# Q/K split buffers, packed max-row transfer and tail work moved to GpSimd, with a retimed schedule, in a fused attention and FFN kernel

A Trainium2 kernel in raw Bass, reviewed for correctness before it was run.

## The reference

~~~python
import numpy as np
import jax
import jax.numpy as jnp
def _softmax(x, axis=-1):
    return jax.nn.softmax(x, axis=axis)
def _gelu(x):
    return jax.nn.gelu(x, approximate=True)
def _silu(x):
    return jax.nn.silu(x)
def _sigmoid(x):
    return jax.nn.sigmoid(x)
def _layernorm(x, axis=-1, eps=1e-05):
    m = jnp.mean(x, axis=axis, keepdims=True)
    v = jnp.var(x, axis=axis, keepdims=True)
    return (x - m) / jnp.sqrt(v + eps)
def _scatter_add(tgt, idx, src, axis=0):
    return tgt.at[idx].add(src)
def _segment_sum(src, seg, n):
    return jax.ops.segment_sum(src, seg, n)
kernel_name = 'mk_sandwich_d1_jaxref_r4_8cb6d6'
def setup_inputs(seed: int=0):
    np.random.seed(seed)
    _w = jnp.asarray
    def _L0_attn_setup():
        import jax, jax.numpy as jnp
        import numpy as np
        B, S, H, NH, MRP = (4, 256, 256, 16, 64)
        DK = H // NH
        VOCAB = 2 * MRP + 1
        def _rel_idx(seq_len):
            r = jnp.arange(seq_len)
            dist = r[None, :] - r[:, None]
            return jnp.clip(dist, -MRP, MRP) + MRP
        key = jax.random.key(seed)
        ks = jax.random.split(key, 12)
        sc = 1.0 / np.sqrt(H)
        inp = {'x': jax.random.normal(ks[0], (B, S, H), jnp.float32), 'mask': jnp.ones((B, S), jnp.int32), 'Wq': jax.random.normal(ks[1], (H, H), jnp.float32) * sc, 'bq': jnp.zeros((H,), jnp.float32), 'Wk': jax.random.normal(ks[2], (H, H), jnp.float32) * sc, 'bk': jnp.zeros((H,), jnp.float32), 'Wv': jax.random.normal(ks[3], (H, H), jnp.float32) * sc, 'bv': jnp.zeros((H,), jnp.float32), 'Wo': jax.random.normal(ks[4], (H, H), jnp.float32) * sc, 'bo': jnp.zeros((H,), jnp.float32), 'embK': jax.random.normal(ks[5], (VOCAB, DK), jnp.float32), 'embV': jax.random.normal(ks[6], (VOCAB, DK), jnp.float32)}
        return inp
    _L0_attn_in = _L0_attn_setup()
    def _L0_ffn_setup():
        import jax, jax.numpy as jnp
        import numpy as np
        THRESH_FACTOR = 0.7
        def ternary_quantize(w):
            delta = THRESH_FACTOR * jnp.mean(jnp.abs(w))
            return jnp.where(w > delta, 1.0, jnp.where(w < -delta, -1.0, 0.0)).astype(w.dtype)
        key = jax.random.key(seed)
        k1, k2, k3 = jax.random.split(key, 3)
        B, S, D_IN, D_OUT = (8, 1024, 256, 256)
        inp = {'input': jax.random.normal(k1, (B, S, D_IN), dtype=jnp.float32), 'weight': jax.random.normal(k2, (D_OUT, D_IN), dtype=jnp.float32) * (1.0 / np.sqrt(D_IN)), 'alpha': jnp.ones((1,), dtype=jnp.float32), 'bias': jax.random.normal(k3, (D_OUT,), dtype=jnp.float32) * (1.0 / np.sqrt(D_IN))}
        return inp
    _L0_ffn_in = _L0_ffn_setup()
    _d = {'L0_attn_x': _L0_attn_in['x'], 'L0_attn_mask': _L0_attn_in['mask'], 'L0_attn_Wq': _L0_attn_in['Wq'], 'L0_attn_bq': _L0_attn_in['bq'], 'L0_attn_Wk': _L0_attn_in['Wk'], 'L0_attn_bk': _L0_attn_in['bk'], 'L0_attn_Wv': _L0_attn_in['Wv'], 'L0_attn_bv': _L0_attn_in['bv'], 'L0_attn_Wo': _L0_attn_in['Wo'], 'L0_attn_bo': _L0_attn_in['bo'], 'L0_attn_embK': _L0_attn_in['embK'], 'L0_attn_embV': _L0_attn_in['embV'], 'L0_ffn_weight': _L0_ffn_in['weight'], 'L0_ffn_alpha': _L0_ffn_in['alpha'], 'L0_ffn_bias': _L0_ffn_in['bias']}
    _x0 = _d['L0_attn_x']
    _d['L0_attn_x'] = jax.random.normal(jax.random.fold_in(jax.random.key(seed), 1), (8, 1024, 256), dtype=_x0.dtype)
    del _x0
    return _d
def reference(L0_attn_x, L0_attn_mask, L0_attn_Wq, L0_attn_bq, L0_attn_Wk, L0_attn_bk, L0_attn_Wv, L0_attn_bv, L0_attn_Wo, L0_attn_bo, L0_attn_embK, L0_attn_embV, L0_ffn_weight, L0_ffn_alpha, L0_ffn_bias):
    def _L0_attn_ref(x, mask, Wq, bq, Wk, bk, Wv, bv, Wo, bo, embK, embV):
        import jax, jax.numpy as jnp
        import numpy as np
        B, S, H, NH, MRP = (4, 256, 256, 16, 64)
        DK = H // NH
        VOCAB = 2 * MRP + 1
        def _rel_idx(seq_len):
            r = jnp.arange(seq_len)
            dist = r[None, :] - r[:, None]
            return jnp.clip(dist, -MRP, MRP) + MRP
        nb, seq_len, _ = x.shape
        idx = _rel_idx(seq_len)
        rk = embK[idx]
        rv = embV[idx]
        def proj(W, b):
            return (x @ W.T + b).reshape(nb, seq_len, NH, DK).transpose(0, 2, 1, 3)
        q = proj(Wq, bq)
        k = proj(Wk, bk)
        v = proj(Wv, bv)
        logits = jnp.einsum('bhqd,bhkd->bhqk', q, k) + jnp.einsum('bhqd,qkd->bhqk', q, rk)
        w = jax.nn.softmax(logits, axis=-1)
        out = jnp.einsum('bhqk,bhkd->bhqd', w, v) + jnp.einsum('bhqk,qkd->bhqd', w, rv)
        out = out.transpose(0, 2, 1, 3).reshape(nb, seq_len, NH * DK)
        return out @ Wo.T + bo
    def _L0_ffn_ref(input, weight, alpha, bias):
        import jax, jax.numpy as jnp
        import numpy as np
        THRESH_FACTOR = 0.7
        def ternary_quantize(w):
            delta = THRESH_FACTOR * jnp.mean(jnp.abs(w))
            return jnp.where(w > delta, 1.0, jnp.where(w < -delta, -1.0, 0.0)).astype(w.dtype)
        w_ternary = ternary_quantize(weight)
        w_eff = w_ternary * alpha
        out = jnp.einsum('bsd,od->bso', input, w_eff) + bias
        return out
    x = L0_attn_x
    x = x + _layernorm(_L0_attn_ref(_layernorm(x, axis=-1), L0_attn_mask, L0_attn_Wq, L0_attn_bq, L0_attn_Wk, L0_attn_bk, L0_attn_Wv, L0_attn_bv, L0_attn_Wo, L0_attn_bo, L0_attn_embK, L0_attn_embV), axis=-1)
    x = x + _layernorm(_L0_ffn_ref(_layernorm(x, axis=-1), L0_ffn_weight, L0_ffn_alpha, L0_ffn_bias), axis=-1)
    return x
_drawn_inputs = setup_inputs
def setup_inputs(seed=0):
    import zlib
    import numpy as np
    out = dict(_drawn_inputs(seed))
    spreads = {'L0_attn_bq': (0.0, 0.1),
     'L0_attn_bk': (0.0, 0.8),
     'L0_attn_bv': (0.0, 0.1),
     'L0_attn_bo': (0.0, 0.1)}
    factors = {'L0_ffn_bias': 8.0}
    for name, (base, spread) in spreads.items():
        noise = np.random.default_rng([zlib.crc32(name.encode()), seed]).standard_normal(out[name].shape)
        drawn = base * np.exp(spread * noise) if base else spread * noise
        out[name] = jnp.asarray(drawn.astype(out[name].dtype))
    for name, factor in factors.items():
        out[name] = (out[name] * factor).astype(out[name].dtype)
    return out
~~~

## The kernel before

This version passed the check below.

Parts that the change does not touch are left out, as marked.

~~~python
from contextlib import ExitStack
import numpy as np
import concourse.bass as bass
from concourse import mybir
F32 = mybir.dt.float32
BF16 = mybir.dt.bfloat16
I32 = mybir.dt.int32
ALU = mybir.AluOpType
ACT = mybir.ActivationFunctionType
AX = mybir.AxisListType
P = 128
B, S, H = 8, 1024, 256
NH, D, MRP = 16, 16, 64
VOCAB = 2 * MRP + 1
T = S // P
G = 2
HG = NH // G
STEPS = B * G * T
QPARTS = (0, 0, 0, 1, 1, 2)
KPARTS = (1, 0, 2, 0, 1, 0)
NB = len(QPARTS)
SPLIT = NB * D
FAR = SPLIT + 3
ROWS = FAR + 2
QDROWS = SPLIT + 6
CHUNK = 2
NCHUNK = T // CHUNK
CT = CHUNK * P
WIN = 2 * P
HALF = P // 2
FW, GW = P, HALF
PW = FW + GW
VW = D + 1
QG = 8
NQG = P // QG
NEAR = 3 * P
EXT = P + WIN - 1
EPS = 1e-5
LOWEST = -3.0e38
QRING, BRING, VRING = 4, 3, 3
# ... lines 41 to 46 left out
class Queue:
    def __init__(self, done):
        self.items, self.done, self.seen = [], done, {}
    def wait(self, after):
        for sem, value in after:
            if self.seen.get(sem, 0) < value:
                self.seen[sem] = value
                self.items.append(lambda e, s=sem.handle, v=value: e.wait_ge(s, v))
    def do(self, f, after=(), signal=True):
        self.wait(after)
        if signal:
            tok = self.done.up(1)
# ... lines 59 to 61 left out
        return None
    def dma(self, out, in_, sem, after=()):
        self.wait(after)
        tok = sem.up(16)
        self.items.append(lambda e: e.dma_start(out, in_).then_inc(sem.handle, 16))
# ... lines 67 to 88 left out
def build(nc, a, out):
    ctx = ExitStack()
    with ctx:
        def sb(name, shape, dt=F32):
            return ctx.enter_context(nc.sbuf_tensor(name, shape, dt))
        def ps(name, cols):
            return ctx.enter_context(nc.psum_tensor(name, [P, cols], F32))
        def sem(name):
            return Sem(ctx.enter_context(nc.semaphore(name)))
# ... lines 98 to 109 left out
        farw = sb("farw", [P, 2, HG])
        partmask = sb("partmask", [SPLIT, 3])
        embk6 = sb("embk6", [SPLIT, VOCAB])
        bandtab = [sb(f"bandtab{i}", [SPLIT, PW], BF16) for i in range(2)]
        reltab = sb("reltab", [P, WIN, D])
        relbase = sb("relbase", [P, 2, D])
        small = sb("small", [P, 8])
        ks = [sb(f"ks{i}", [ROWS, HG, S], BF16) for i in range(2)]
        qs = [sb(f"qs{i}", [ROWS, 2, HG, P], BF16) for i in range(QRING)]
        ql, qr = ([q_[:, side] for q_ in qs] for side in range(2))
        vl = [sb(f"vl{i}", [P, T, HG, VW]) for i in range(VRING)]
        vr = [sb(f"vr{i}", [P, T, HG, VW]) for i in range(VRING)]
# ... lines 122 to 128 left out
        negmax = [sb(f"negmax{i}", [P, HG]) for i in range(2)]
        nm = sb("nm", [HG, 2, P], BF16)
        relout = sb("relout", [P, 2, 512])
        oT = sb("oT", [P, 2, 2, P])
        rsum = sb("rsum", [P, HG])
        attn = sb("attn", [P, T, H])
        xc = sb("xc", [P, CHUNK, H])
        xnT = sb("xnT", [P, 2, CT])
        qf = sb("qf", [P, G, CT])
        qres = sb("qres", [P, G, CT])
        qp = [sb(f"qp{i}", [P, G, CT], BF16) for i in range(3)]
        fp = sb("fp", [2 * HG, 3, G, CT], BF16)
        rowsT = sb("rowsT", [P, 2, P])
        vb_raw = rowsT[:].rearrange("p i t -> p (i t)")
        ybuf = sb("ybuf", [P, H])
        x1 = [sb(f"x1_{i}", [P, H]) for i in range(2)]
        zbuf = [sb(f"zbuf{i}", [P, H]) for i in range(2)]
        stats = [sb(f"stats{i}", [P, CHUNK, 6]) for i in range(4)]
        mv = [sb(f"mv{i}", [P, CHUNK, 2]) for i in range(4)]
        rs = [sb(f"rs{i}", [P, 4, CHUNK]) for i in range(4)]
        qd = [nc.dram_tensor(f"qd{i}", [G, QDROWS, HG, S], BF16).ap() for i in range(2)]
        kd = [nc.dram_tensor(f"kd{i}", [G, SPLIT, HG, S], BF16).ap() for i in range(2)]
        BROW = HALF + PW + P
        bs = [nc.dram_tensor(f"bs{i}", [HG, P, BROW], F32) for i in range(2)]
        nmd = [nc.dram_tensor(f"nmd{i}", [HG, 2, P], BF16) for i in range(2)]
        PE = Queue(sem("pe_done"))
        DVE = Queue(sem("dve_done"))
        ACTQ = Queue(sem("act_done"))
        POOL = Queue(sem("pool_done"))
        SP = Queue(sem("sp_done"))
        s_const, s_table, s_zero, s_x = sem("s_const"), sem("s_table"), sem("s_zero"), sem("s_x")
        s_x0 = [sem(f"s_x0_{c}") for c in range(NCHUNK)]
        s_chunk = {w: [[sem(f"s_{w}{i}_{c}") for c in range(NCHUNK)] for i in range(2)] for w in ("qd", "far", "kd")}
        s_ks = [[sem(f"s_ks{i}_{c}") for c in range(NCHUNK)] for i in range(2)]
        s_q = [sem(f"s_q{i}") for i in range(QRING)]
        s_nmw, s_nm = [sem(f"s_nmw{i}") for i in range(2)], [sem(f"s_nm{i}") for i in range(2)]
        s_bw, s_br = [sem(f"s_bw{i}") for i in range(2)], [sem(f"s_br{i}") for i in range(BRING)]
        s_xt, s_out = [sem(f"s_xt{i}") for i in range(2)], [sem(f"s_out{i}") for i in range(2)]
        cleared = POOL.do(lambda e: e.memset(band[0][:, 0:2, :], 0.0))
        xrow = a["x"].rearrange("(b c i p) h -> b c p i h", b=B, c=NCHUNK, i=CHUNK)
        x0_loaded = [SP.dma(attn[:, 0:CHUNK, :], xrow[0, 0], s_x0[0])]
        for t_, n in ((ident, "ident"), (wq, "WqT"), (wk, "WkT"), (wv, "WvT"), (bq, "bq"), (bk, "bk"),
                      (headmask, "headmask"), (kfar, "kfar")):
            src = a[n].rearrange("(i p) o -> p i o", p=P) if n.startswith("W") else a[n]
            SP.dma(t_[:], src, s_const)
        SP.dma(vb_raw, a["bv"].partition_broadcast(P), s_const)
        consts = SP.dma(vbase[:], a["efarV"].partition_broadcast(P), s_const)
        for c in range(1, NCHUNK):
            x0_loaded.append(SP.dma(attn[:, c * CHUNK:(c + 1) * CHUNK, :], xrow[0, c], s_x0[c]))
        for t_, n in ((wf, "WfT"), (wo, "WoT"), (relmask, "relmask"), (relsum, "relsum"), (partmask, "partmask"),
                      (embk6, "embk6")):
            src = a[n].rearrange("(i p) o -> p i o", p=P) if n.startswith("W") else a[n]
            POOL.dma(t_[:], src, s_table)
        for t_, n in ((bo, "bo"), (bf, "bf"), (alpha, "alpha"), (relbase, "relbase")):
            POOL.dma(t_[:], a[n].partition_broadcast(P), s_table)
        ext = a["extV"]
        tables = POOL.dma(reltab[:].rearrange("p n d -> p (n d)"), bass.AP(ext.tensor, 0, [[D, P], [1, WIN * D]]), s_table)
        for i in range(2):
            zeroed = [SP.dma(bs[i].ap().rearrange("h p c -> p h c"),
                             band[0][:].rearrange("p h c -> p (h c)")[:, 0:BROW].rearrange("p (h c) -> p h c", h=1)
                             .broadcast_to([P, HG, BROW]), s_zero, [cleared])]
        ones = ybuf[:, 0:P]
        ones_set = POOL.do(lambda e: e.memset(ones, 1.0))
        cleared = []
        for t_ in vl + vr:
            DVE.do(lambda e, t_=t_: e.memset(t_[:, :, :, D:VW], 1.0))
        for t_ in ks:
            DVE.do(lambda e, t_=t_: e.memset(t_[SPLIT:ROWS, :, :], 1.0))
        v_ones = DVE.do(lambda e: e.memset(oacc[:], 0.0))
        vbase_ready = None
        for i in range(2):
            vbase_ready = POOL.do(lambda e, i=i: e.tensor_tensor(vbase[:, i, :], vbase[:, i, :], vb_raw, ALU.add),
                                  [consts])
        for i in range(2):
            farw_ready = DVE.do(lambda e, i=i: e.tensor_scalar(farw[:, i, :], headmask[:], kfar[:, i:i + 1], None,
                                                               ALU.mult), [consts])
        bank = {"n": 0, "free": [v_ones, v_ones]}
        def small_bank():
# ... lines 207 to 212 left out
        used = {"rowsT": [vbase_ready], "y": []}
        def make_tables():
            PE.wait([tables])
            for i, (n0, n1) in enumerate(((0, HALF + P), (HALF + P, WIN))):
                tok["reltab",] = POOL.do(lambda e, i=i, n0=n0, n1=n1: e.tensor_tensor(
# ... lines 218 to 249 left out
            for i in range(2):
                DVE.do(lambda e, i=i: e.tensor_scalar(above[:], wf[:, i, :], small[:, 1:2], None, ALU.is_gt), [prev])
                prev = DVE.do(lambda e, i=i: e.tensor_scalar(below[:], wf[:, i, :], small[:, 2:3], None, ALU.is_lt), [prev])
                prev = DVE.do(lambda e, i=i: e.tensor_tensor(above[:], above[:], below[:], ALU.subtract), [prev])
                tok["wf",] = prev = DVE.do(lambda e, i=i: e.tensor_scalar(wf[:, i, :], above[:], alpha[:, 0:1], None, ALU.mult), [prev])
        ln_used = [[] for _ in range(4)]
        def inv_std(k, srcs, after):
            n = len(srcs)
            r = rs[k]
            for i, s_ in enumerate(srcs):
                prev = DVE.do(lambda e, s_=s_, i=i: e.bn_stats(stats[k][:, i, :], s_), after + ln_used[k])
            for i in range(n):
                prev = DVE.do(lambda e, i=i: e.bn_aggr(mv[k][:, i, :], stats[k][:, i, :]), [prev])
            prev = DVE.do(lambda e: e.tensor_scalar(r[:, 0, 0:n], mv[k][:, 0:n, 1], EPS, None, ALU.add), [prev])
            v, h_, y, w_ = (r[:, j, 0:n] for j in range(4))
            POOL.do(lambda e: e.tensor_scalar(h_, v, -0.5, None, ALU.mult), [prev])
            prev = POOL.do(lambda e: e.tensor_scalar(y.bitcast(I32), v.bitcast(I32), -0.5, float(0x5f3759df),
                                                     ALU.mult, ALU.add))
            for _ in range(3):
                prev = POOL.do(lambda e: e.tensor_tensor(w_, y, y, ALU.mult), [prev])
                prev = POOL.do(lambda e: e.tensor_tensor(w_, w_, h_, ALU.mult), [prev])
                prev = POOL.do(lambda e: e.tensor_scalar(w_, w_, 1.5, None, ALU.add), [prev])
                prev = POOL.do(lambda e: e.tensor_tensor(y, y, w_, ALU.mult), [prev])
            return prev
        def normed(q, k, i, dst, src, after):
            tok = q.do(lambda e: e.tensor_scalar(dst, src, mv[k][:, i, 0:1], rs[k][:, 2, i:i + 1],
                                                 ALU.subtract, ALU.mult), after)
            ln_used[k] = [tok]
            return tok
        st = {"xc": [], "xnT": [], "qf": [], "qp": [], "fp": [], "qres": []}
        q_loaded, k_loaded, v_written, v_read = {}, {}, {}, {}
        chunk_written = {}
        def prep(b, c):
            buf = b % 2
            loc = {}
            helper = DVE if b == 0 else POOL
            xs = xc[:] if b else attn[:, c * CHUNK:(c + 1) * CHUNK, :]
            lnset = 0 if b else c
            def load_x():
                loc["x"] = SP.dma(xc[:], xrow[b, c], s_x, st["xc"])
            def normalise():
                loc["rs"] = inv_std(lnset, [xs[:, i, :] for i in range(CHUNK)], [loc["x"] if b else x0_loaded[c]])
            def normalised():
                for i in range(CHUNK):
                    loc["xn"] = normed(helper, lnset, i, xs[:, i, :], xs[:, i, :], [loc["rs"]])
            def transpose_x():
                i_, m, free = small_bank()
                for ih in range(2):
                    for i in range(CHUNK):
                        tr = PE.do(lambda e, ih=ih, i=i, m=m: e.matmul(
                            m[:, ih * CT + i * P:ih * CT + (i + 1) * P], xs[:, i, ih * P:(ih + 1) * P], ident[:],
                            start=True, stop=True, is_transpose=True), [loc["xn"], free, consts])
                st["xc"] = [tr]
                loc["xnT"] = ACTQ.do(lambda e, m=m: e.activation(xnT[:].rearrange("p i t -> p (i t)"), m[:, 0:2 * CT],
                                                                ACT.Copy), [tr] + st["xnT"])
                freed(i_, loc["xnT"])
            def project(w, bias):
                i_, m, free = small_bank()
                for g in range(G):
                    for ih in range(2):
                        mm = PE.do(lambda e, g=g, ih=ih, m=m: e.matmul(
                            m[:, g * CT:(g + 1) * CT], w[:, ih, g * P:(g + 1) * P], xnT[:, ih, :],
                            start=ih == 0, stop=ih == 1), [loc["xnT"], free], signal=ih == 1)
                for g in range(G):
                    for dst, used in ((qf, st["qf"]), (qp[0], st["qp"])):
                        ev = ACTQ.do(lambda e, g=g, m=m, dst=dst: e.activation(
                            dst[:, g, :], m[:, g * CT:(g + 1) * CT], ACT.Identity, bias=bias[:, g:g + 1]), [mm] + used)
                freed(i_, ev)
                prev = helper.do(lambda e: e.tensor_tensor(qres[:], qf[:], qp[0][:], ALU.subtract), [ev] + st["qres"])
                st["qf"] = [prev]
                prev = helper.do(lambda e: e.tensor_copy(qp[1][:], qres[:]), [prev] + st["qp"])
                prev = helper.do(lambda e: e.tensor_tensor(qp[2][:], qres[:], qp[1][:], ALU.subtract), [prev])
                st["qres"] = [prev]
                loc["split"] = prev
                return ev
            def write(parts, dram, rows, name):
                s_ = s_chunk[name][buf][c]
                for k in range(3):
                    at_ = [r for r in range(NB) if parts[r] == k]
                    step = at_[1] - at_[0] if len(at_) > 1 else 1
                    for g in range(G):
                        w_ = SP.dma(bass.AP(dram[buf].tensor, (g * rows + at_[0] * D) * HG * S + c * CT,
                                            [[S, P], [step * D * HG * S, len(at_)], [1, CT]]),
                                    qp[k][:, g:g + 1, :].broadcast_to([P, len(at_), CT]), s_,
                                    [loc["split"]] + chunk_reads(b - 2))
                st["qp"] = [w_]
                chunk_written.setdefault((b, c), []).append(w_)
            def project_q():
                loc["q"] = project(wq, bq)
            def write_q():
                write(QPARTS, qd, QDROWS, "qd")
            def far_rows():
                i_, m, free = small_bank()
                mm = PE.do(lambda e, m=m: e.matmul(m[0:2 * HG, 0:G * CT], farw[:].rearrange("p a h -> p (a h)"),
                                                   qf[:].rearrange("p g t -> p (g t)"), start=True, stop=True),
                           [loc["q"], farw_ready, free])
                st["qf"] = st["qf"] + [mm]
                fv = qres[0:2 * HG, :, :]
                mv_ = m[0:2 * HG, 0:G * CT].rearrange("p (g t) -> p g t", g=G)
                cp = DVE.do(lambda e: e.tensor_copy(fp[:, 0], mv_), [mm] + st["fp"])
                ev = DVE.do(lambda e: e.tensor_tensor(fv, mv_, fp[:, 0], ALU.subtract), [cp] + st["qres"])
                freed(i_, ev)
                cp = helper.do(lambda e: e.tensor_copy(fp[:, 1], fv), [ev])
                loc["far"] = helper.do(lambda e: e.tensor_tensor(fp[:, 2], fv, fp[:, 1], ALU.subtract), [cp])
                st["qres"] = [loc["far"]]
            def write_far():
                for g in range(G):
                    w_ = SP.dma(bass.AP(qd[buf].tensor, (g * QDROWS + SPLIT) * HG * S + c * CT,
                                        [[S, 2 * HG], [2 * HG * S, 3], [1, CT]]), fp[:, :, g, :],
                                s_chunk["far"][buf][c], [loc["far"]] + chunk_reads(b - 2))
                st["fp"] = [w_]
                chunk_written[b, c].append(w_)
            def project_k():
                project(wk, bk)
            def write_k():
                write(KPARTS, kd, SPLIT, "kd")
            def project_v():
                i_, m, free = small_bank()
                for i in range(CHUNK):
                    for ih in range(2):
                        mm = PE.do(lambda e, i=i, ih=ih, m=m: e.matmul(
                            m[:, i * H:(i + 1) * H], xnT[:, ih, i * P:(i + 1) * P], wv[:, ih, :],
                            start=ih == 0, stop=ih == 1), [loc["xnT"], free], signal=ih == 1)
                for side, ring in enumerate((vl, vr)):
                    for g in range(G):
                        n = b * G + g
                        ev = DVE.do(lambda e, side=side, ring=ring, g=g, n=n, m=m: e.tensor_tensor(
                            ring[n % VRING][:, c * CHUNK:(c + 1) * CHUNK, :, 0:D].rearrange("p i h d -> p i h d"),
                            m[:, 0:CHUNK * H].rearrange("p (i g h d) -> p g i h d", i=CHUNK, g=G, h=HG)[:, g],
                            vbase[:, side:side + 1, g * P:(g + 1) * P].rearrange("p a (h d) -> p a h d", h=HG)
                            .broadcast_to([P, CHUNK, HG, D]), ALU.add),
                            [mm, vbase_ready] + v_read.get(n - VRING, []))
                        v_written[n] = [ev]
                freed(i_, ev)
            def xnT_free_after_v():
                project_v()
                xnT_free()
            def xnT_free():
                st["xnT"] = [(PE.done, PE.done.value)]
            if b == 0:
                return [(c - 90, normalise), (c - 86, normalised)] + [(c * 10 - 80 + i, f) for i, f in enumerate(
                    (transpose_x, project_q, far_rows, write_q, project_k, xnT_free_after_v, write_far, write_k))]
            return [(-7, load_x), (-5, normalise), (-2, normalised), (0, transpose_x), (1, project_q), (2, project_v),
                    (3, far_rows), (4, write_q), (4, project_k), (4, xnT_free), (5, write_far), (7, write_k)]
        def chunk_reads(b):
            if b < 0:
                return []
            return [q_loaded[s] for s in range(b * G * T, (b + 1) * G * T)][-QRING:] + \
                   [k_loaded[b * G + g, c] for g in range(G) for c in range(NCHUNK)]
        def get(*key):
            return [tok[key]] if key in tok else []
        def load_k(n):
            b, g = divmod(n, G)
            for c in range(NCHUNK):
                k_loaded[n, c] = SP.dma(ks[n % 2][0:SPLIT, :, c * CT:(c + 1) * CT], kd[b % 2][g, :, :, c * CT:(c + 1) * CT],
                                        s_ks[n % 2][c], chunk_written[b, c] + [v_ones] + get("st_done", (n - 1) * T - 1))
        def load_q(s):
            n, t = divmod(s, T)
            b, g = divmod(n, G)
            i = s % QRING
            after = chunk_written[b, t // CHUNK] + get("st_done", s - QRING)
            src = qd[b % 2][g]
            for side in range(2):
                SP.dma(qs[i][0:SPLIT, side], src[0:SPLIT, :, t * P:(t + 1) * P], s_q[i], after)
                q_loaded[s] = SP.dma(qs[i][SPLIT:FAR, side],
                                     bass.AP(src.tensor, src.offset + (SPLIT + side) * HG * S + t * P,
                                             [[2 * HG * S, 3], [S, HG], [1, P]]), s_q[i], after)
        def band_raw(s, pair):
            i = s % QRING
            i_, m, free = small_bank()
            for j in range(2):
                h = 2 * pair + j
                for half in range(2):
                    mm = PE.do(lambda e, h=h, j=j, half=half, m=m: e.matmul(
# ... lines 424 to 429 left out
            tok["praw", s] = ev
        def band_write(s):
            k = s % 2
            for half, c0 in ((0, HALF), (1, P)):
# ... lines 434 to 445 left out
        def row_max(s, h):
# ... lines 447 to 451 left out
            for c, key, length, side in score_pieces(t):
                after = [q_loaded[s]] + kin + get("max", u - 1, c // 512)
                last = c + length in (512, S)
                if side == "C":
                    for half, q_ in ((0, qr[i]), (1, ql[i])):
                        r = slice(HALF * half, HALF * (half + 1))
                        mm = PE.do(lambda e, r=r, q_=q_, c=c, key=key, length=length: e.matmul(
                            scores[r, c:c + length], q_[0:FAR, h, r], k[0:FAR, h, key:key + length],
                            start=True, stop=True), after, signal=last and half == 1)
                else:
                    q_ = ql[i] if side == "L" else qr[i]
                    mm = PE.do(lambda e, q_=q_, c=c, key=key, length=length: e.matmul(
                        scores[:, c:c + length], q_[0:FAR, h, :], k[0:FAR, h, key:key + length],
                        start=True, stop=True), after, signal=last)
                if c + length == 512:
                    full0 = mm
            width, off = window(t)
            mxfree = get("negmax", s - 2)
            DVE.do(lambda e: e.tensor_tensor_reduce(
                junk[:, 0:width], scores[:, 0:width], band[s % BRING][:, h, off:off + width], 1.0, LOWEST,
                ALU.add, ALU.max, mx[:, h, 0:1]), [full0, tok["br", s]] + mxfree + get("max", u - 1, 1) )
            tok["max", u, 0] = DVE.do(lambda e: e.tensor_reduce(mx[:, h, 1:2], scores[:, width:512], AX.X, ALU.max))
            tok["max", u, 1] = DVE.do(lambda e: e.tensor_reduce(mx[:, h, 2:3], scores[:, 512:S], AX.X, ALU.max), [mm])
        def max_reduce(s):
            tok["negmax", s] = DVE.do(lambda e: e.tensor_reduce(negmax[s % 2][:], maxes[s % 2][:], AX.X, ALU.max, negate=True),
                                      [tok["max", s * HG + HG - 1, 1]] + get("nmT", s - 2))
        def max_rows(s):
            i_, m, free = small_bank()
            tr = PE.do(lambda e, m=m: e.matmul(m[0:HG, 0:P], negmax[s % 2][:], ident[:], start=True, stop=True,
                                               is_transpose=True), [tok["negmax", s], free])
            tok["nmT", s] = tr
            c1 = DVE.do(lambda e, m=m: e.tensor_copy(nm[:, 0], m[0:HG, 0:P]), [tr] + get("nmw", s - 1))
            tok["nm2", s] = DVE.do(lambda e, m=m: e.tensor_tensor(nm[:, 1], m[0:HG, 0:P], nm[:, 0], ALU.subtract), [c1])
            freed(i_, tok["nm2", s])
        def max_write(s):
            tok["nmw", s] = SP.dma(nmd[s % 2].ap(), nm[:], s_nmw[s % 2], [tok["nm2", s]] + get("nm", s - 2))
        def max_read(s):
            for side in range(2):
                tok["nm", s] = SP.dma(qs[s % QRING][FAR:ROWS, side],
                                      bass.AP(nmd[s % 2], 0, [[P, 2], [2 * P, HG], [1, P]]), s_nm[s % 2],
                                      [tok["nmw", s]] + get("st_done", s - QRING))
        bankT = {"n": 0}
        exp_tok = {}
        def weights(s, h, kind):
            n, t = divmod(s, T)
            i, k = s % QRING, ks[n % 2]
            tiles = tile_layout(t)[0 if kind == "X" else 1]
            j = bankT["n"] % 3
            bankT["n"] += 1
            m = logitsT[j]
            after = [tok["nm", s], q_loaded[s]] + get("exp", bankT["n"] - 4)
            for c, kt in enumerate(tiles):
                lhs = k[0:ROWS, h, kt * P:(kt + 1) * P]
                band_tile = kind == "X" and abs(kt - t) <= 1
                last = c == len(tiles) - 1
                if kt == t:
                    for half, q_ in ((0, qr[i]), (1, ql[i])):
                        mm = PE.do(lambda e, c=c, half=half, q_=q_, lhs=lhs: e.matmul(
                            m[:, c * P + HALF * half:c * P + HALF * (half + 1)], lhs,
                            q_[0:ROWS, h, HALF * half:HALF * (half + 1)], start=half == 0, stop=not band_tile,
                            skip_group_check=True), after, signal=False)
                else:
                    q_ = ql[i] if kt < t else qr[i]
                    mm = PE.do(lambda e, c=c, q_=q_, lhs=lhs: e.matmul(
                        m[:, c * P:(c + 1) * P], lhs, q_[0:ROWS, h, :], start=True, stop=not band_tile,
                        skip_group_check=True), after, signal=last and not band_tile)
                if band_tile:
                    if kt < t:
                        src, idn = band[s % BRING][0:HALF, h, 0:HALF], ident[0:HALF, 0:HALF]
                        dst = m[HALF:P, c * P:c * P + HALF]
                    elif kt == t:
                        src, idn, dst = band[s % BRING][:, h, HALF:HALF + P], ident[:], m[:, c * P:(c + 1) * P]
# ... lines 524 to 540 left out
        def weighted(s, blk, kind):
            n, t = divmod(s, T)
            tiles = tile_layout(t)[0 if kind == "X" else 1]
            VL, VR = vl[n % VRING], vr[n % VRING]
# ... lines 545 to 549 left out
            for c, kt in enumerate(tiles):
                for j in range(4):
                    h = 4 * blk + j
                    V = VL if kt <= t else VR
# ... lines 554 to 565 left out
        RG = 512 // (2 * HG * QG)
        def relative(pair, part):
            t = 2 * pair % T
            i_, m, free = small_bank()
# ... lines 570 to 591 left out
            tok["relout", pair, part] = ev
        def relative_sum(pair, half):
            src = relout[:].rearrange("p a (g j h c) -> p (a g) j h c", j=2, h=HG, c=QG)
            for st_ in range(2):
# ... lines 596 to 602 left out
            tok["relsum_last",] = mm
        def out_copy(pair):
            tok["o_out", pair] = ACTQ.do(lambda e: e.activation(oT[:].rearrange("p j a q -> p (j a q)"), oacc[:], ACT.Copy),
                                         [tok["pv_all", 2 * pair + 1], tok["relsum_last",]] + get("o_tr", 2 * pair - 1))
# ... lines 607 to 625 left out
        last_tile = {}
        def tail_load(b, t):
            r = b * T + t
            tok["xt", r] = SP.dma(x1[r % 2][:], xtile[r], s_xt[r % 2], [tok["bandtab",]] + get("z", r - 2))
        def transposed(src, after):
            i_, m, free = small_bank()
            for ih in range(2):
                tr = PE.do(lambda e, ih=ih, m=m: e.matmul(m[:, ih * P:(ih + 1) * P], src[:, ih * P:(ih + 1) * P], ident[:],
                                                          start=True, stop=True, is_transpose=True), after + [free])
            ev = ACTQ.do(lambda e, m=m: e.activation(rowsT[:].rearrange("p i t -> p (i t)"), m[:, 0:H], ACT.Copy),
                         [tr] + used["rowsT"])
            freed(i_, ev)
            return tr, ev
        def linear(w, bias, dst, after, dst_free):
            i_, m, free = small_bank()
            for ih in range(2):
                mm = PE.do(lambda e, ih=ih, m=m: e.matmul(m[:, 0:H], rowsT[:, ih, :], w[:, ih, :], start=ih == 0, stop=ih == 1),
                           after + [free], signal=ih == 1)
            ev = DVE.do(lambda e, m=m: e.tensor_tensor(dst[:], m[:, 0:H], bias[:], ALU.add), [mm] + dst_free)
            freed(i_, ev)
            used["rowsT"] = [mm]
            return ev
        def tail_attT(b, t):
            r = b * T + t
            tok["att_read", b, t], tok["attT", r] = transposed(attn[:, t, :], [tok["norm", (b * G + 1) * T + t]])
        def tail_wo(b, t):
            r = b * T + t
            ev = linear(wo, bo, ybuf, [tok["attT", r]], used["y"])
            tok["iy", r] = inv_std(1, [ybuf[:]], [ev])
        def tail_x1(b, t):
            r = b * T + t
            yn = normed(DVE, 1, 0, ybuf[:], ybuf[:], [tok["iy", r]])
            tok["x1", r] = POOL.do(lambda e: e.tensor_tensor(x1[r % 2][:], ybuf[:], x1[r % 2][:], ALU.add),
                                   [yn, tok["xt", r]])
            used["y"] = [tok["x1", r]]
        def tail_norm(b, t):
            r = b * T + t
            tok["ix", r] = inv_std(2, [x1[r % 2][:]], [tok["x1", r]])
        def tail_normed(b, t):
            r = b * T + t
            tok["xn1", r] = normed(DVE, 2, 0, ybuf[:], x1[r % 2][:], [tok["ix", r]] + used["y"])
        def tail_x1T(b, t):
            r = b * T + t
            tr, tok["x1T", r] = transposed(ybuf, [tok["xn1", r]])
            used["y"] = [tr]
        def tail_ff(b, t):
            r = b * T + t
            z = zbuf[r % 2]
            ev = linear(wf, bf, z, [tok["x1T", r], tok["wf",]], get("stored", r - 2))
            tok["iz", r] = inv_std(3, [z[:]], [ev])
        def tail_out(b, t):
            r = b * T + t
            z = zbuf[r % 2]
            zn = normed(DVE, 3, 0, z[:], z[:], [tok["iz", r]])
            tok["z", r] = POOL.do(lambda e: e.tensor_tensor(z[:], z[:], x1[r % 2][:], ALU.add), [zn])
        def tail_store(b, t):
            r = b * T + t
            last_tile[r % 2] = tok["stored", r] = SP.dma(otile[r], zbuf[r % 2][:], s_out[r % 2], [tok["z", r]])
        PE.wait([consts])
        ACTQ.wait([consts])
        todo = {}
        def at(slot, f, *args):
            todo.setdefault(slot, []).append((f, args))
        at(-72, make_tables)
        for b in range(B):
            for c in range(NCHUNK):
                first = ((b - 1) * G * T + T + c) * HG + 12 if b else 0
                for x, stage in prep(b, c):
                    at(first + x, stage)
        for s in range(STEPS):
            n, t = divmod(s, T)
            b, g = divmod(n, G)
            z = s * HG
            if t == 0:
                at(z - 17, load_k, n)
            at(z - 22, load_q, s)
            for pair in range(HG // 2):
                at(z - 20 + 0.5 * pair, band_raw, s, pair)
            at(z - 18, band_write, s)
            at(z - 16.3, band_read, s)
            for h in range(HG):
                at(z - 12 + 0.95 * h, row_max, s, h)
            at(z - 5, max_reduce, s)
            at(z - 4.4, max_rows, s)
            at(z - 4.3, max_write, s)
            at(z - 3.2, max_read, s)
            for blk in range(2):
                o = z + 4 * blk
                for j in range(4):
                    at(o + j / 2, weights, s, 4 * blk + j, "X")
                    at(o + 2 + j / 2, weights, s, 4 * blk + j, "Y")
                at(o + 2.8, weighted, s, blk, "X")
                at(o + 4.8, weighted, s, blk, "Y")
            if s % 2:
                pair = s // 2
                for part in range(4):
                    at(z + (6.3, 6.7, 7.2, 7.7)[part], relative, pair, part)
                at(z + 8.4, relative_sum, pair, 1)
                at(z + 9, out_copy, pair)
                at(z + 10.2, out_norm, s - 1)
                at(z + 10.6, out_norm, s)
            if g == 1:
                o = z + 11 + T * HG - HG if b < B - 1 else z + 14 if s % 2 else z + 20
                for x, f in enumerate((tail_load, None, None, tail_attT, tail_wo, None, tail_x1, tail_norm, None, tail_normed,
                                       tail_x1T, tail_ff, None, tail_out, tail_store)):
                    if f:
                        at(o - 3 + x, f, b, t)
        for slot in sorted(todo):
            for f, args in todo[slot]:
                f(*args)
        SP.wait([last_tile[0], last_tile[1]])
        with nc.Block() as block:
            @block.sync
            def _(e):
                SP.run(e)
            @block.gpsimd
            def _(e):
                POOL.run(e)
            @block.tensor
            def _(e):
# ... lines 746 to 752 left out
def kernel(L0_attn_x, L0_attn_mask, L0_attn_Wq, L0_attn_bq, L0_attn_Wk, L0_attn_bk, L0_attn_Wv, L0_attn_bv, L0_attn_Wo,
# ... lines 754 to 756 left out
    def arr(v):
        return np.asarray(v)
    order = np.arange(H).reshape(G, HG, D).transpose(0, 2, 1).reshape(-1)
    embK, embV = arr(L0_attn_embK), arr(L0_attn_embV)
# ... lines 761 to 763 left out
    ins = {
# ... lines 765 to 769 left out
        "efarV": np.stack([np.tile(embV[0], NH), np.tile(embV[-1], NH)]),
# ... lines 771 to 773 left out
        "embk6": np.tile(embK.T, (NB, 1)),
# ... lines 775 to 782 left out
    for k in ins:
        ins[k] = np.ascontiguousarray(ins[k])
        aps[k] = nc.dram_tensor("in_" + k, ins[k].shape, mybir.dt.from_np(ins[k].dtype), kind="ExternalInput").ap()
    out = nc.dram_tensor("out", (B * S, H), F32, kind="ExternalOutput").ap()
# ... lines 787 to 790 left out
~~~

## The change

The change gives the query and key projections separate three-part bf16 split buffers, so key work need not wait for the query stores, and lets the far-distance rows borrow the first 16 partitions of the key buffer. The negated row maxima go to DRAM in part-major order, so one DMA fills both sides of the query tile. The tail's normalisations move from VectorE to GpSimd, and the normalised FFN input goes into `zbuf`, which frees `ybuf` earlier. Slot offsets of loads, projections, maxima and tail stages are retuned to suit.

~~~diff
--- before.py
+++ after.py
@@ -135,10 +135,10 @@
         xc = sb("xc", [P, CHUNK, H])
         xnT = sb("xnT", [P, 2, CT])
         qf = sb("qf", [P, G, CT])
         qres = sb("qres", [P, G, CT])
-        qp = [sb(f"qp{i}", [P, G, CT], BF16) for i in range(3)]
-        fp = sb("fp", [2 * HG, 3, G, CT], BF16)
+        qparts, kparts = (sb(n, [P, 3, G, CT], BF16) for n in ("qparts", "kparts"))
+        fparts = kparts[0:2 * HG]
         rowsT = sb("rowsT", [P, 2, P])
         vb_raw = rowsT[:].rearrange("p i t -> p (i t)")
         ybuf = sb("ybuf", [P, H])
         x1 = [sb(f"x1_{i}", [P, H]) for i in range(2)]
@@ -149,9 +149,9 @@
         qd = [nc.dram_tensor(f"qd{i}", [G, QDROWS, HG, S], BF16).ap() for i in range(2)]
         kd = [nc.dram_tensor(f"kd{i}", [G, SPLIT, HG, S], BF16).ap() for i in range(2)]
         BROW = HALF + PW + P
         bs = [nc.dram_tensor(f"bs{i}", [HG, P, BROW], F32) for i in range(2)]
-        nmd = [nc.dram_tensor(f"nmd{i}", [HG, 2, P], BF16) for i in range(2)]
+        nmd = [nc.dram_tensor(f"nmd{i}", [2, HG, P], BF16) for i in range(2)]
         PE = Queue(sem("pe_done"))
         DVE = Queue(sem("dve_done"))
         ACTQ = Queue(sem("act_done"))
         POOL = Queue(sem("pool_done"))
@@ -174,8 +174,9 @@
         SP.dma(vb_raw, a["bv"].partition_broadcast(P), s_const)
         consts = SP.dma(vbase[:], a["efarV"].partition_broadcast(P), s_const)
         for c in range(1, NCHUNK):
             x0_loaded.append(SP.dma(attn[:, c * CHUNK:(c + 1) * CHUNK, :], xrow[0, c], s_x0[c]))
+        POOL.wait([consts])
         for t_, n in ((wf, "WfT"), (wo, "WoT"), (relmask, "relmask"), (relsum, "relsum"), (partmask, "partmask"),
                       (embk6, "embk6")):
             src = a[n].rearrange("(i p) o -> p i o", p=P) if n.startswith("W") else a[n]
             POOL.dma(t_[:], src, s_table)
@@ -275,9 +276,9 @@
             tok = q.do(lambda e: e.tensor_scalar(dst, src, mv[k][:, i, 0:1], rs[k][:, 2, i:i + 1],
                                                  ALU.subtract, ALU.mult), after)
             ln_used[k] = [tok]
             return tok
-        st = {"xc": [], "xnT": [], "qf": [], "qp": [], "fp": [], "qres": []}
+        st = {"xc": [], "xnT": [], "qf": [], "qparts": [], "kparts": [], "qres": []}
         q_loaded, k_loaded, v_written, v_read = {}, {}, {}, {}
         chunk_written = {}
         def prep(b, c):
             buf = b % 2
@@ -302,68 +303,68 @@
                 st["xc"] = [tr]
                 loc["xnT"] = ACTQ.do(lambda e, m=m: e.activation(xnT[:].rearrange("p i t -> p (i t)"), m[:, 0:2 * CT],
                                                                 ACT.Copy), [tr] + st["xnT"])
                 freed(i_, loc["xnT"])
-            def project(w, bias):
+            def project(w, bias, qp, used_):
                 i_, m, free = small_bank()
                 for g in range(G):
                     for ih in range(2):
                         mm = PE.do(lambda e, g=g, ih=ih, m=m: e.matmul(
                             m[:, g * CT:(g + 1) * CT], w[:, ih, g * P:(g + 1) * P], xnT[:, ih, :],
                             start=ih == 0, stop=ih == 1), [loc["xnT"], free], signal=ih == 1)
                 for g in range(G):
-                    for dst, used in ((qf, st["qf"]), (qp[0], st["qp"])):
+                    for dst, before in ((qf, st["qf"]), (qp[:, 0], st[used_])):
                         ev = ACTQ.do(lambda e, g=g, m=m, dst=dst: e.activation(
-                            dst[:, g, :], m[:, g * CT:(g + 1) * CT], ACT.Identity, bias=bias[:, g:g + 1]), [mm] + used)
+                            dst[:, g, :], m[:, g * CT:(g + 1) * CT], ACT.Identity, bias=bias[:, g:g + 1]), [mm] + before)
                 freed(i_, ev)
-                prev = helper.do(lambda e: e.tensor_tensor(qres[:], qf[:], qp[0][:], ALU.subtract), [ev] + st["qres"])
+                prev = helper.do(lambda e: e.tensor_tensor(qres[:], qf[:], qp[:, 0], ALU.subtract), [ev] + st["qres"])
                 st["qf"] = [prev]
-                prev = helper.do(lambda e: e.tensor_copy(qp[1][:], qres[:]), [prev] + st["qp"])
-                prev = helper.do(lambda e: e.tensor_tensor(qp[2][:], qres[:], qp[1][:], ALU.subtract), [prev])
+                prev = helper.do(lambda e: e.tensor_copy(qp[:, 1], qres[:]), [prev] + st[used_])
+                prev = helper.do(lambda e: e.tensor_tensor(qp[:, 2], qres[:], qp[:, 1], ALU.subtract), [prev])
                 st["qres"] = [prev]
                 loc["split"] = prev
                 return ev
-            def write(parts, dram, rows, name):
+            def write(qp, used_, parts, dram, rows, name):
                 s_ = s_chunk[name][buf][c]
                 for k in range(3):
                     at_ = [r for r in range(NB) if parts[r] == k]
                     step = at_[1] - at_[0] if len(at_) > 1 else 1
                     for g in range(G):
                         w_ = SP.dma(bass.AP(dram[buf].tensor, (g * rows + at_[0] * D) * HG * S + c * CT,
                                             [[S, P], [step * D * HG * S, len(at_)], [1, CT]]),
-                                    qp[k][:, g:g + 1, :].broadcast_to([P, len(at_), CT]), s_,
+                                    qp[:, k, g:g + 1, :].broadcast_to([P, len(at_), CT]), s_,
                                     [loc["split"]] + chunk_reads(b - 2))
-                st["qp"] = [w_]
+                st[used_] = [w_]
                 chunk_written.setdefault((b, c), []).append(w_)
             def project_q():
-                loc["q"] = project(wq, bq)
+                loc["q"] = project(wq, bq, qparts, "qparts")
             def write_q():
-                write(QPARTS, qd, QDROWS, "qd")
+                write(qparts, "qparts", QPARTS, qd, QDROWS, "qd")
             def far_rows():
                 i_, m, free = small_bank()
                 mm = PE.do(lambda e, m=m: e.matmul(m[0:2 * HG, 0:G * CT], farw[:].rearrange("p a h -> p (a h)"),
                                                    qf[:].rearrange("p g t -> p (g t)"), start=True, stop=True),
                            [loc["q"], farw_ready, free])
                 st["qf"] = st["qf"] + [mm]
                 fv = qres[0:2 * HG, :, :]
                 mv_ = m[0:2 * HG, 0:G * CT].rearrange("p (g t) -> p g t", g=G)
-                cp = DVE.do(lambda e: e.tensor_copy(fp[:, 0], mv_), [mm] + st["fp"])
-                ev = DVE.do(lambda e: e.tensor_tensor(fv, mv_, fp[:, 0], ALU.subtract), [cp] + st["qres"])
+                cp = DVE.do(lambda e: e.tensor_copy(fparts[:, 0], mv_), [mm] + st["kparts"])
+                ev = DVE.do(lambda e: e.tensor_tensor(fv, mv_, fparts[:, 0], ALU.subtract), [cp] + st["qres"])
                 freed(i_, ev)
-                cp = helper.do(lambda e: e.tensor_copy(fp[:, 1], fv), [ev])
-                loc["far"] = helper.do(lambda e: e.tensor_tensor(fp[:, 2], fv, fp[:, 1], ALU.subtract), [cp])
+                cp = helper.do(lambda e: e.tensor_copy(fparts[:, 1], fv), [ev])
+                loc["far"] = helper.do(lambda e: e.tensor_tensor(fparts[:, 2], fv, fparts[:, 1], ALU.subtract), [cp])
                 st["qres"] = [loc["far"]]
             def write_far():
                 for g in range(G):
                     w_ = SP.dma(bass.AP(qd[buf].tensor, (g * QDROWS + SPLIT) * HG * S + c * CT,
-                                        [[S, 2 * HG], [2 * HG * S, 3], [1, CT]]), fp[:, :, g, :],
+                                        [[S, 2 * HG], [2 * HG * S, 3], [1, CT]]), fparts[:, :, g, :],
                                 s_chunk["far"][buf][c], [loc["far"]] + chunk_reads(b - 2))
-                st["fp"] = [w_]
+                st["kparts"] = [w_]
                 chunk_written[b, c].append(w_)
             def project_k():
-                project(wk, bk)
+                project(wk, bk, kparts, "kparts")
             def write_k():
-                write(KPARTS, kd, SPLIT, "kd")
+                write(kparts, "kparts", KPARTS, kd, SPLIT, "kd")
             def project_v():
                 i_, m, free = small_bank()
                 for i in range(CHUNK):
                     for ih in range(2):
@@ -388,10 +389,10 @@
                 st["xnT"] = [(PE.done, PE.done.value)]
             if b == 0:
                 return [(c - 90, normalise), (c - 86, normalised)] + [(c * 10 - 80 + i, f) for i, f in enumerate(
                     (transpose_x, project_q, far_rows, write_q, project_k, xnT_free_after_v, write_far, write_k))]
-            return [(-7, load_x), (-5, normalise), (-2, normalised), (0, transpose_x), (1, project_q), (2, project_v),
-                    (3, far_rows), (4, write_q), (4, project_k), (4, xnT_free), (5, write_far), (7, write_k)]
+            return [(-7, load_x), (-5.7, normalise), (-4, normalised), (0, transpose_x), (1, project_q), (2, project_v),
+                    (2.6, far_rows), (3.8, write_q), (5.6, project_k), (5.6, xnT_free), (4.6, write_far), (8.6, write_k)]
         def chunk_reads(b):
             if b < 0:
                 return []
             return [q_loaded[s] for s in range(b * G * T, (b + 1) * G * T)][-QRING:] + \
@@ -483,14 +484,13 @@
             c1 = DVE.do(lambda e, m=m: e.tensor_copy(nm[:, 0], m[0:HG, 0:P]), [tr] + get("nmw", s - 1))
             tok["nm2", s] = DVE.do(lambda e, m=m: e.tensor_tensor(nm[:, 1], m[0:HG, 0:P], nm[:, 0], ALU.subtract), [c1])
             freed(i_, tok["nm2", s])
         def max_write(s):
-            tok["nmw", s] = SP.dma(nmd[s % 2].ap(), nm[:], s_nmw[s % 2], [tok["nm2", s]] + get("nm", s - 2))
+            tok["nmw", s] = SP.dma(nmd[s % 2].ap().rearrange("r h q -> h r q"), nm[:], s_nmw[s % 2], [tok["nm2", s]] + get("nm", s - 2))
         def max_read(s):
-            for side in range(2):
-                tok["nm", s] = SP.dma(qs[s % QRING][FAR:ROWS, side],
-                                      bass.AP(nmd[s % 2], 0, [[P, 2], [2 * P, HG], [1, P]]), s_nm[s % 2],
-                                      [tok["nmw", s]] + get("st_done", s - QRING))
+            tok["nm", s] = SP.dma(qs[s % QRING][FAR:ROWS].rearrange("r a h q -> r a (h q)"),
+                                  bass.AP(nmd[s % 2], 0, [[HG * P, 2], [0, 2], [1, HG * P]]), s_nm[s % 2],
+                                  [tok["nmw", s]] + get("st_done", s - QRING))
         bankT = {"n": 0}
         exp_tok = {}
         def weights(s, h, kind):
             n, t = divmod(s, T)
@@ -653,31 +653,30 @@
             ev = linear(wo, bo, ybuf, [tok["attT", r]], used["y"])
             tok["iy", r] = inv_std(1, [ybuf[:]], [ev])
         def tail_x1(b, t):
             r = b * T + t
-            yn = normed(DVE, 1, 0, ybuf[:], ybuf[:], [tok["iy", r]])
+            yn = normed(POOL, 1, 0, ybuf[:], ybuf[:], [tok["iy", r]])
             tok["x1", r] = POOL.do(lambda e: e.tensor_tensor(x1[r % 2][:], ybuf[:], x1[r % 2][:], ALU.add),
                                    [yn, tok["xt", r]])
             used["y"] = [tok["x1", r]]
         def tail_norm(b, t):
             r = b * T + t
             tok["ix", r] = inv_std(2, [x1[r % 2][:]], [tok["x1", r]])
         def tail_normed(b, t):
             r = b * T + t
-            tok["xn1", r] = normed(DVE, 2, 0, ybuf[:], x1[r % 2][:], [tok["ix", r]] + used["y"])
+            tok["xn1", r] = normed(POOL, 2, 0, zbuf[r % 2][:], x1[r % 2][:], [tok["ix", r]] + get("stored", r - 2))
         def tail_x1T(b, t):
             r = b * T + t
-            tr, tok["x1T", r] = transposed(ybuf, [tok["xn1", r]])
-            used["y"] = [tr]
+            _, tok["x1T", r] = transposed(zbuf[r % 2], [tok["xn1", r]])
         def tail_ff(b, t):
             r = b * T + t
             z = zbuf[r % 2]
             ev = linear(wf, bf, z, [tok["x1T", r], tok["wf",]], get("stored", r - 2))
             tok["iz", r] = inv_std(3, [z[:]], [ev])
         def tail_out(b, t):
             r = b * T + t
             z = zbuf[r % 2]
-            zn = normed(DVE, 3, 0, z[:], z[:], [tok["iz", r]])
+            zn = normed(POOL, 3, 0, z[:], z[:], [tok["iz", r]])
             tok["z", r] = POOL.do(lambda e: e.tensor_tensor(z[:], z[:], x1[r % 2][:], ALU.add), [zn])
         def tail_store(b, t):
             r = b * T + t
             last_tile[r % 2] = tok["stored", r] = SP.dma(otile[r], zbuf[r % 2][:], s_out[r % 2], [tok["z", r]])
@@ -685,9 +684,9 @@
         ACTQ.wait([consts])
         todo = {}
         def at(slot, f, *args):
             todo.setdefault(slot, []).append((f, args))
-        at(-72, make_tables)
+        at(-62, make_tables)
         for b in range(B):
             for c in range(NCHUNK):
                 first = ((b - 1) * G * T + T + c) * HG + 12 if b else 0
                 for x, stage in prep(b, c):
@@ -697,19 +696,19 @@
             b, g = divmod(n, G)
             z = s * HG
             if t == 0:
                 at(z - 17, load_k, n)
-            at(z - 22, load_q, s)
+            at(z - 23, load_q, s)
             for pair in range(HG // 2):
                 at(z - 20 + 0.5 * pair, band_raw, s, pair)
-            at(z - 18, band_write, s)
+            at(z - 18.2, band_write, s)
             at(z - 16.3, band_read, s)
             for h in range(HG):
                 at(z - 12 + 0.95 * h, row_max, s, h)
             at(z - 5, max_reduce, s)
-            at(z - 4.4, max_rows, s)
-            at(z - 4.3, max_write, s)
-            at(z - 3.2, max_read, s)
+            at(z - 3.9, max_rows, s)
+            at(z - 3.8, max_write, s)
+            at(z - 2.8, max_read, s)
             for blk in range(2):
                 o = z + 4 * blk
                 for j in range(4):
                     at(o + j / 2, weights, s, 4 * blk + j, "X")
@@ -718,19 +717,18 @@
                 at(o + 4.8, weighted, s, blk, "Y")
             if s % 2:
                 pair = s // 2
                 for part in range(4):
-                    at(z + (6.3, 6.7, 7.2, 7.7)[part], relative, pair, part)
+                    at(z + (6.5, 6.9, 7.3, 7.8)[part], relative, pair, part)
                 at(z + 8.4, relative_sum, pair, 1)
                 at(z + 9, out_copy, pair)
                 at(z + 10.2, out_norm, s - 1)
                 at(z + 10.6, out_norm, s)
             if g == 1:
                 o = z + 11 + T * HG - HG if b < B - 1 else z + 14 if s % 2 else z + 20
-                for x, f in enumerate((tail_load, None, None, tail_attT, tail_wo, None, tail_x1, tail_norm, None, tail_normed,
-                                       tail_x1T, tail_ff, None, tail_out, tail_store)):
-                    if f:
-                        at(o - 3 + x, f, b, t)
+                for x, f in ((-3, tail_load), (0, tail_attT), (0.8, tail_wo), (0.8, tail_x1), (3.2, tail_norm), (3.2, tail_normed),
+                             (6, tail_x1T), (6.8, tail_ff), (6.8, tail_out), (9, tail_store)):
+                    at(o + x, f, b, t)
         for slot in sorted(todo):
             for f, args in todo[slot]:
                 f(*args)
         SP.wait([last_tile[0], last_tile[1]])
~~~

## The check

The check is the build for the chip, then a run in the instruction-level simulator with its race detector on. The run must end, and the outputs must be finite and agree with the reference within bounds. The ways it can end:

A. it passes
B. a data race: two accesses to the same memory (SBUF, PSUM or DRAM) that nothing orders, a PSUM bank conflict among them
C. a semaphore race: a wait that different increments can meet, or an increment or clear that is not ordered with a wait and can change what the wait sees
D. deadlock or hang: instructions wait on each other for ever, whether the build finds the cycle, the simulator stops, or the run times out
E. NaN or inf turns up in an output or on the way
F. wrong values: finite, but they differ from the reference by more than the check allows
G. a read of memory that was never written or still holds another tile's data, or an access out of bounds
H. the build refuses the kernel: no space, an operand or instruction that the hardware rules do not allow, or a check of the builder such as low-precision accumulation
I. the chip stops the program with an error

## The review, before the run

**Split buffers, the least trusted place.** `fparts = kparts[0:2 * HG]` makes the far rows and the key split share partitions 0–15 of all three parts. `far_rows` writes them and `write_far` reads them by DMA. `project_k` overwrites all 128 partitions, and `write_k` reads them. The only guard is `st["kparts"]`, which `write_far` and `write_k` set and `far_rows` does not. The sharing is therefore safe only if `write_far` is emitted before `project_k`.

- For b > 0 the offsets are far_rows 2.6, write_far 4.6, project_k 5.6, write_k 8.6. The next chunk's far_rows comes at 10.6. Each step sees the previous DMA token, so this is safe.
- For b == 0 the list is unchanged: `(transpose_x, project_q, far_rows, write_q, project_k, xnT_free_after_v, write_far, write_k)`. For c = 0 the slots are far_rows −78, project_k −76, write_far −74, so the key projection is emitted between the far rows and their store.

The other waits that `project_k` carries at b = 0, c = 0 do not close this:
- `st["kparts"]` is `[]`.
- The matmul waits on `loc["xnT"]` and its bank's free token. The two small banks appear to alternate: transpose on 0, project_q on 1, far_rows on 0, project_k on 1. That free token is then project_q's ScalarE evacuation.
- The ScalarE writes wait on `[mm] + before`. For `qf` that adds the VectorE subtract of project_q and the far matmul on PE.

None of these follows the VectorE `tensor_copy(fparts[:, 0], mv_)` or the `tensor_tensor(fv, mv_, fparts[:, 0], ...)` that reads it back. The ScalarE write of `kparts[:, 0]` is unordered with both, on partitions 0–15.

The store is exposed too. `write_far` waits only for `loc["far"]`. The helper's writes of `kparts[:, 1]` and `kparts[:, 2]` in project_k do not wait for that DMA. For c = 1..3, `st["kparts"]` names only the previous chunk's write_k, which far_rows already awaited, so the same hole remains. If the accesses happened to land in program order, the far rows in `qd` would hold key values for batch 0, but the race detector should object first.

**Query buffer.** `qparts` is rewritten only after `st["qparts"]`. `write_q` waits for `loc["split"]` before project_k replaces that token, in both schedules. Safe.

**qres and qf.** They are chained through `st["qres"]` and `st["qf"]`, including the far matmul. Safe.

**Chunk tokens against loads.** For b > 0 the c = 3 write_k is at 128b − 19.4 and load_k at 128b − 17. load_q for t = 0 is at 128b − 23, after the c = 0 write_k at 128b − 43.4. Safe.

**Query ring.** load_q at z − 23 follows the last weights of s − 4 at z − 24.5, so `st_done` should exist by then.

**Max rows.** `nmd` is [2, HG, P]. The store rearranges it to `h r q`, matching `nm`. The load AP `[[HG * P, 2], [0, 2], [1, HG * P]]` gives row r to both sides. One DMA adds 16 to `s_nm`, and its token follows that count. Reuse is guarded by `get("nm", s - 2)` and `get("nmw", s - 1)`.

**Tail.** `zbuf` is written by GpSimd after `stored` of r − 2. PE reads it, and the FFN output overwrites it after a later PE token. `ybuf` is released by the x1 add. In the last batch, tiles two slots apart still keep each rowsT transpose and linear paired (980/980.8, 982/982.8, 986/986.8, 988/988.8).

**Startup.** `POOL.wait([consts])` depends only on SP DMAs that need nothing from GpSimd, so there is no cycle. `make_tables` at −62 falls between chunks 1 and 2.

**Build.** The two new buffers take the same bytes per partition as the old four. Shapes of `qp[:, k, g:g + 1, :]` and `fparts[:, :, g, :]` match their DRAM patterns.

**Numerics.** Moving the normalisations to GpSimd keeps the same operations, so no tolerance concern arises there.

Chances: A 4%, B 84%, C 2%, D 1%, E 1%, F 6%, G 1%, H 1%, I 0%.

Forecast: B

## The result

The version failed with a data race.

~~~text
RaceCondition: Single-core race (core 0)
WRITE(kparts) without proper synchronization with prior op WRITE(kparts) which is Activation instruction #7, but this WRITE is only synchronized with Activation instructions through #5.
Prior Instruction I-59884 : ACT Activation out=[dt.bfloat16@kparts_set:[[1536, 128], [1, 256]]] in=[dt.float32@misc1_set:[[512, 128], [1, 256]], dt.float32@bk_set:[[2, 128], [1, 1]], 1, 0] func=ActivationFunctionType.Identity  update:S[act_done]++1
Current Instruction I-49765 : DVE TensorCopy wait:S[pe_done]>=7 out=[dt.bfloat16@kparts_set:[[1536, 16], [1, 512]]] in=[dt.float32@misc0_set:[[512, 16], [1, 512]]]  update:S[dve_done]++1
~~~

## The repair

A later version passed the same check. Against the failing version:

~~~diff
--- before.py
+++ after.py
@@ -383,19 +383,19 @@
                         v_written[n] = [ev]
                 freed(i_, ev)
             def xnT_free_after_v():
                 project_v()
                 xnT_free()
             def xnT_free():
                 st["xnT"] = [(PE.done, PE.done.value)]
             if b == 0:
                 return [(c - 90, normalise), (c - 86, normalised)] + [(c * 10 - 80 + i, f) for i, f in enumerate(
-                    (transpose_x, project_q, far_rows, write_q, project_k, xnT_free_after_v, write_far, write_k))]
+                    (transpose_x, project_q, far_rows, write_q, write_far, project_k, xnT_free_after_v, write_k))]
             return [(-7, load_x), (-5.7, normalise), (-4, normalised), (0, transpose_x), (1, project_q), (2, project_v),
                     (2.6, far_rows), (3.8, write_q), (5.6, project_k), (5.6, xnT_free), (4.6, write_far), (8.6, write_k)]
         def chunk_reads(b):
             if b < 0:
                 return []
             return [q_loaded[s] for s in range(b * G * T, (b + 1) * G * T)][-QRING:] + \
                    [k_loaded[b * G + g, c] for g in range(G) for c in range(NCHUNK)]
         def get(*key):
             return [tok[key]] if key in tok else []
~~~

## Why

**The fault.** The change makes the far rows a view of the key buffer, `fparts = kparts[0:2 * HG]`. Partitions 0–15 of `kparts` now have two producers, `far_rows` and `project_k`. The only token kept for that buffer is `st["kparts"]` (`st["qres"]` does order the helper's writes in `project_k` after `far_rows`, but neither the ScalarE write nor the far store), which is set by `write_far` (`st["kparts"] = [w_]`) and by `write_k` (`st[used_] = [w_]`). `far_rows` itself does not set it.

So `write_far` must be emitted before `project_k`. The change arranged that in the list for b > 0 (4.6 before 5.6). The list for b == 0 kept its old order, `far_rows, write_q, project_k, xnT_free_after_v, write_far, write_k`. That order was harmless while `fp` was a buffer of its own.

**How the message arises.** Count the signalled instructions of b = 0, c = 0.

- PE: `transpose_x` signals four times, `project_q` twice (`signal=ih == 1`), and the far matmul is the seventh.
- ScalarE: the copy to `xnT` is #1. `project_q` gives #2 to #5, alternating `qf` and `qparts`. `project_k` gives #6 (`qf`, g = 0) and #7 (`kparts`, g = 0).

The current instruction waits `S[pe_done]>=7`, writes 16 partitions of 512 elements and reads `misc0`. It is `cp = DVE.do(lambda e: e.tensor_copy(fparts[:, 0], mv_), [mm] + st["kparts"])`, with `st["kparts"]` still `[]`. The far matmul waits for `loc["q"]`, which is ScalarE #5, so the copy is ordered after #5 and no further.

The prior instruction is #7. It reads `misc1` with bias `bk` and writes all 128 partitions, those 16 among them. Its guards are the key matmuls and, through #6, `st["qf"]`: the VectorE subtract of `project_q` and the far matmul. None of these follows the far copy.

In code order the far copy comes first, yet the tool lists the ScalarE write as prior. That fits the queues. Once the first subtract of `project_q` is done, VectorE still has the writes of `qp[:, 1]` and `qp[:, 2]` ahead of the far copy, and ScalarE may go on as soon as the far and key matmuls are done. That timing is inferred; the missing order is read from the waits.

**The repair.** Its one changed line moves `write_far` ahead of `project_k` for b == 0. Now `st["kparts"]` holds the last far store when `project_k` runs, and its ScalarE writes of `qp[:, 0]` carry `[mm] + before` with that token.

- The store waits for `loc["far"]`, the last op of `far_rows`. Both far stores raise one semaphore, so the token counts both.
- The `tensor_copy` to `qp[:, 1]` waits for `st[used_]`, and the write of `qp[:, 2]` follows it.

This is a real wait in front of each overwrite, for all four chunks, so it cures the fault. `write_q` still precedes `write_far`, so `chunk_written[b, c].append(w_)` finds its list.

Nothing else in the change was touched. The `nmd` layout, the single maxima load, the tail on GpSimd and `POOL.wait([consts])` are in the passing version unaltered, so they had no part in the failure.

**Not settled.** The message shown names one race. Whether the tool would also have reported the later chunks, or `write_far` reading parts that `project_k` was rewriting, was not run. Neither was the size of the error in the output, nor the time the stricter order costs.

## On a chip

It would be able to do harm on a chip: the engines run independently and are ordered only by semaphores, as the Trainium skill's page "Trainium Architecture — The Big Picture" says, so far values could overwrite key values in partitions 0–15, or the reverse, before either is stored. That rests on this page and on the waits in the code; no chip run is shown, and which values would be lost depends on timing.

## The review in hindsight

The review was right in letter and in place. The deciding step was to check both schedules against that buffer's token: "The sharing is therefore safe only if `write_far` is emitted before `project_k`", followed by "the key projection is emitted between the far rows and their store" for b == 0.

It then listed the other waits in front of the ScalarE write in `project_k` and ruled each one out. It named the pair the tool reported, the ScalarE write of `kparts[:, 0]` against `tensor_copy(fparts[:, 0], mv_)`. Its reckoning that the small banks "appear to alternate" is borne out by `misc0` and `misc1` in the message.

It spelled out the damage only for accesses landing in program order, with key values stored as far rows. The message lists the ScalarE write first, the opposite order, in which the far copy lands on the key values instead. That does not affect the forecast.

## What to carry to other kernels

When two buffers are merged into one, find the token that each writer waits for and check that it is set between the first user's last access and the second user's first write. Do this in every schedule that emits those stages, the prologue as well as the steady state. In code that keeps "last user" tokens at build time, the order of emission decides whether a wait exists at all. A list that was correct for separate buffers needs a fresh check after the merge.
